# A change to a kernel

A Trainium2 kernel in raw Bass. Each change is traced through the code before it is run; then its result is given, and at the end why.

## The inputs

From the reference program:

~~~python
kernel_name = 'mk_gnn_ffn_d1_gnn_r32_57d9bd'
~~~

The reference program's inputs, by name, type and shape:

~~~text
x: float32 [3125, 256]
src: int32 [53125]
dst: int32 [53125]
edge_type_16: int32 [53125]
edge_weight1: float32 [53125, 1]
L0_gnn_weight: float32 [16, 256, 256]
L0_ffn_Wr: float32 [256, 8]
L0_ffn_br: float32 [8]
L0_ffn_W1: float32 [8, 256, 512]
L0_ffn_b1: float32 [8, 512]
L0_ffn_W2: float32 [8, 512, 256]
L0_ffn_b2: float32 [8, 256]
L0_ffn_gamma: float32 [256]
L0_ffn_beta: float32 [256]
~~~

## The kernel

This version passes the check below. Parts that the changes do not touch are left out, as marked.

~~~python
import numpy as np
import concourse.bass as bass
from concourse import mybir
from contextlib import ExitStack
F32 = mybir.dt.float32
F32R = mybir.dt.float32r
I32 = mybir.dt.int32
U32 = mybir.dt.uint32
ALU = mybir.AluOpType
ACT = mybir.ActivationFunctionType
AX = mybir.AxisListType
P = 128
N_NODES, D = 3125, 256
N_RELS = 16
N_EDGES = 53125
N_EXPERTS, D_FF, TOP_K = 8, 512, 2
LN_EPS = 1e-5
CAPACITY = float(-(-N_NODES * 5 // (4 * N_EXPERTS)))
KH = D // P
OFF = P // 2
NT = -(-(N_NODES + OFF) // P)
LAST = N_NODES + OFF - (NT - 1) * P
CHUNK = 512
NCH = -(-N_EDGES // CHUNK)
CT = CHUNK // P
TAIL = N_EDGES - (NCH - 1) * CHUNK
NO_NODE = 1 << 19
N_TILES = NCH * CT
GT = 3
NGR = -(-N_TILES // GT)
WINS = (11, 11, 12)
FARTHEST = 16
STEP = 11
WK = max(WINS) * N_RELS
GN = FARTHEST + WINS[-1]
GN_LAST = STEP + WINS[1]
RN = 3 * P
RW = RN + GN
FRONT = 32
PACE = N_NODES * GT * P / N_EDGES
def drift(g):
    return min(GN, 10 + 2 * min(g, NGR - 1 - g))
def first_node(g):
    return PACE * g - drift(g)
def last_node(g):
    return min(PACE * g + drift(g) + GN - 1, N_NODES - 1 + GN)
GROUPS_FOR = [min([g for g in range(1, NGR) if first_node(g) + OFF >= P * (t + 1)] + [NGR]) for t in range(NT)]
TILES_BEFORE = [max(0, int(last_node(g) + OFF - RN) // P + 1) if last_node(g) + OFF >= RN else 0 for g in range(NGR)]
CROSSES = [int(PACE * g + drift(g) + GN + OFF) // RN > int(max(0, first_node(g)) + OFF) // RN for g in range(NGR)]
RAW = 2
RAW_BEHIND = (1, 2, 3) + (5,) * (GT * RAW - 3)
UNITS = N_RELS * KH
PER_GROUP = 6
def plan():
    at, out = 0, []
    for g in range(NGR):
        start = at
        while at < NT * UNITS and at - start < PER_GROUP and GROUPS_FOR[at // UNITS] < g + 2 * (at < UNITS):
            at += 1
        out.append((start, at))
    out.append((at, NT * UNITS))
    return out
PLAN = plan()
FIRST_CHECK = 20
CHECK_TILE = next(t for t in range(NT) if GROUPS_FOR[t] > FIRST_CHECK + 15)
DONE_AT = [next(g for g in range(NGR + 1) if PLAN[g][1] >= (t + 1) * UNITS) for t in range(NT)]
assert all(TILES_BEFORE[g] == 0 or DONE_AT[TILES_BEFORE[g] - 1] <= g for g in range(NGR))
XBLOCKS = ((0, 3), (3, 8), (8, 14), (14, 19), (19, 23), (23, NT))
TG = 2 * P
NG = -(-NT * P // TG)
NF = D_FF // P
NQ = TOP_K * NF
NU = NQ // 2
ACOLS = NG * TG
KEYS = P * N_RELS
NEWTON = 11
KEPT_BUSY = 8
EARLY = GROUPS_FOR[0]
assert NT % 2 == 1 and NG == 13 and EARLY < DONE_AT[0]
def gnn_ffn(nc, x_in, src_in, dst_in, rel_in, norm_in, w_in, wr_in, br_in, w1_in, b1_in, w2_in, b2_in,
            gamma_in, beta_in, out):
    xn_d = nc.dram_tensor("xn_d", [NT * P - OFF, D], F32, kind="Internal").ap()
    xn_tiles = xn_d[P - OFF:, :].rearrange("(t p) d -> p t d", p=P)
    ctx = ExitStack()
    with ctx:
        base = [16512]
        def region(nbytes):
            at = base[0]
            base[0] = at + -(-nbytes // 32) * 32
            assert base[0] <= nc.sbuf_usable_end, base[0]
            return at
        def at(name, shape, dtype, offset):
            return nc.alloc_sbuf_tensor_at(name, shape, dtype, offset=offset)
        def sb(name, shape, dtype=F32):
            return at(name, shape, dtype, region(4 * int(np.prod(shape[1:]))))
        def sem(name):
            return ctx.enter_context(nc.semaphore(name))
        x = sb("x", [P, NT, D])
        acc = sb("acc", [P, KH, ACOLS])
        r_xl = region(4 * 2 * NG * D)
        xl = at("xl", [P, 2 * NG, D], F32, r_xl)
        r_check = r_xl + 4 * 16 * D
        w0 = at("w0", [P, NGR], F32, r_check)
        b1_rows = at("b1_rows", [N_EXPERTS * NF, P], F32, r_check + 576)
        fl = at("fl", [P, 2, N_TILES], F32, r_check + 1088)
        fl_row = at("fl_row", [1, 8, NGR + 1], F32, r_check + 4416)
        after_group = at("after_group", [P, GT * NGR], F32, r_check + 4416)
        first_row = at("first_row", [P, NGR], F32, r_check + 6112)
        behind = at("behind", [P, NGR], F32, r_check + 6688)
        tile_first = at("tile_first", [P, GT * NGR], F32, r_check + 8896 - 1344)
        ident = sb("ident", [P, P])
        ones = sb("ones", [P, P])
        minus_half = sb("minus_half", [P, 6])
        eps = sb("eps", [P, 6])
        gamma = sb("gamma", [P, D])
        beta = sb("beta", [P, D])
        wr = sb("wr", [P, KH, N_EXPERTS])
        b1t = sb("b1t", [P, N_EXPERTS * NF])
        b1s = sb("b1s", [P, NQ])
        mean_sum = sb("mean_sum", [P, KH, NT])
        mean = sb("mean", [P, KH])
        mean_part = sb("mean_part", [P, KH])
        rt = sb("rt", [1, 16, N_EXPERTS])
        warm = sb("warm", [1, 2])
        top_i = sb("top_i", [1, 8], U32)
        w_cols = sb("w_cols", [P, TOP_K])
        br = sb("br", [1, N_EXPERTS])
        stat1 = sb("stat1", [P, NT, 6])
        mv1 = sb("mv1", [P, NT, 2])
        ve1 = sb("ve1", [P, NT])
        rstd1 = sb("rstd1", [P, NT])
        nb1 = sb("nb1", [P, NT])
        stat2 = sb("stat2", [P, 2, 6])
        mv2 = sb("mv2", [P, 2, 2])
        half_ve = sb("half_ve", [P, 2])
        root2 = sb("root2", [P, 2])
        rec2 = sb("rec2", [P, 2])
        m2 = sb("m2", [P, 2])
        y2 = sb("y2", [P, 2])
        stat = sb("stat", [P, 2, 6])
        mv3 = sb("mv3", [P, 2, 2, 2])
        var_eps = sb("var_eps", [P, 2])
        rstd3 = sb("rstd3", [P, 2 * NG])
        r_cols = region(3 * 4 * N_TILES)
        idx_col = at("idx_col", [P, NCH, CT], I32, r_cols)
        norm_col = at("norm_col", [P, NCH, CT], F32, r_cols + 4 * N_TILES)
        key_col = at("key_col", [P, NCH, CT], F32, r_cols + 8 * N_TILES)
        place_t = sb("place_t", [1, GT * NGR], I32)
        ring_ends = sb("ring_ends", [P, 1])
        ring_ends_i = sb("ring_ends_i", [P, 1], I32)
        b2c = at("b2c", [P, D], F32, r_cols)
        b2_pair = at("b2_pair", [P, TOP_K, D], F32, r_cols + 1024)
        iota = sb("iota", [P, WK])
        place0 = sb("place0", [1, NGR], I32)
        place1 = sb("place1", [1, NGR], I32)
        flag = sb("flag", [1, 2], I32)
        fl_col = sb("fl_col", [P, 2])
        out_of_step = sb("out_of_step", [1, 1])
        norm_flat = norm_col[:].rearrange("p c j -> p (c j)")
        idx_flat = idx_col[:].rearrange("p c j -> p (c j)")
        key_flat = key_col[:].rearrange("p c j -> p (c j)")
        r_w = region(32768)
        w = at("w", [P, N_RELS, KH, D], F32, r_w)
        g_hi = at("g_hi", [P, 2, NQ, TG], F32R, r_w)
        g_lo = at("g_lo", [P, 2, NQ, TG], F32R, r_w + 16384)
        r_agg = region(53248)
        xn = at("xn", [P, NT, D], F32, r_agg)
        r_rows = r_agg + 4 * NT * D
        src_rows = at("src_rows", [NCH, CHUNK], I32, r_rows)
        rel_rows = at("rel_rows", [NCH, CHUNK], I32, r_rows + 2048)
        dst_rows = at("dst_rows", [NCH, CHUNK], I32, r_rows + 4096)
        norm_rows = at("norm_rows", [NCH, CHUNK], F32, r_rows + 6144)
        srcf_rows = at("srcf_rows", [NCH, CHUNK], F32, r_rows + 8192)
        relf_rows = at("relf_rows", [NCH, CHUNK], F32, r_rows + 10240)
        dstf_rows = at("dstf_rows", [NCH, CHUNK], F32, r_rows + 12288)
        r_meta = r_rows + 14336
        dst_col = at("dst_col", [P, NCH, CT], F32, r_meta)
        rel_col = at("rel_col", [P, NCH, CT], F32, r_meta + 1664)
        iota_i = at("iota_i", [P, WK], I32, r_meta + 3328)
        assert r_meta + 3328 + 4 * WK <= r_agg + 53248
        ring = at("ring", [P, FRONT + KH * N_RELS * RW], F32, r_agg)
        agg = ring[:, FRONT:FRONT + KH * N_RELS * RW].rearrange("p (h r n) -> p h r n", h=KH, r=N_RELS)
        agg_before = ring[:, 0:KH * N_RELS * RW].rearrange("p (h r n) -> p h r n", h=KH, r=N_RELS)
        w1_hi = at("w1_hi", [P, TOP_K, KH, D_FF], F32R, r_agg)
        w1_lo = at("w1_lo", [P, TOP_K, KH, D_FF], F32R, r_agg + 8192)
        w2_hi = at("w2_hi", [P, NQ, D], F32R, r_agg + 16384)
        w2_lo = at("w2_lo", [P, NQ, D], F32R, r_agg + 24576)
        w2_raw = at("w2_raw", [P, NQ, D], F32, r_agg + 32768)
        xs_hi = at("xs_hi", [P, 2, KH, TG], F32R, r_agg + 40960)
        xs_lo = at("xs_lo", [P, 2, KH, TG], F32R, r_agg + 45056)
        g = at("g", [P, 2, 2, TG], F32, r_agg + 49152)
        fb_agg = at("fb_agg", [P, KH, N_RELS, P], F32, r_agg)
        fb_int = at("fb_int", [P, KEYS], I32, r_agg + 16384)
        fb_iota = at("fb_iota", [P, KEYS], F32, r_agg + 24576)
        fb_sel = at("fb_sel", [P, KEYS], F32R, r_agg + 32768)
        fb_gath = at("fb_gath", [P, CT, D], F32, r_agg + 40960)
        fb_hi = at("fb_hi", [P, D], F32R, r_agg + 45056)
        fb_lo = at("fb_lo", [P, D], F32R, r_agg + 46080)
        fb_zero = at("fb_zero", [P, P], F32, r_agg + 47104)
        fb_idx = at("fb_idx", [P, CT], I32, r_agg + 47616)
        fb_stat = at("fb_stat", [P, 6], F32, r_agg + 47648)
        fb_mv = at("fb_mv", [P, 2], F32, r_agg + 47680)
        fb_row = at("fb_row", [P, D], F32, r_agg + 48128)
        fb_root = at("fb_root", [P, 3], F32, r_agg + 47712)
        r_edge = region(32768)
        gath = at("gath", [P, 4 * GT, D], F32, r_edge)
        hi = at("hi", [P, 2 * GT, D], F32R, r_edge + 12288)
        lo = at("lo", [P, 2 * GT, D], F32R, r_edge + 18432)
        sel = at("sel", [P, 2, GT, WK], F32R, r_edge + 24576)
        r_raw = r_edge + 24576 + 4 * 2 * GT * WK
        raw_stat = at("raw_stat", [P, GT * RAW, 6], F32, r_raw)
        raw_mv = at("raw_mv", [P, GT * RAW, 2], F32, r_raw + 224)
        raw_cols = at("raw_cols", [P, 6, GT * RAW], F32, r_raw + 320)
        assert r_raw + 320 + 24 * GT * RAW <= r_edge + 32768
        w1_all = at("w1_all", [P, N_EXPERTS, KH, D_FF], F32, r_edge)
        z = at("z", [P, 2, 2, D], F32, r_edge)
        o = at("o", [P, 2, 2, D], F32, r_edge + 4096)
        ps = ctx.enter_context(nc.psum_tensor("ps", [P, 8, 512], F32))
        bank = [ps[:, i, :] for i in range(8)]
        win_flat = bank[7][:, 0:N_TILES]
        x_in_sem = [sem(f"x_in{b}") for b in range(len(XBLOCKS))]
        src_here, dst_here, rel_here, norm_here = sem("src_here"), sem("dst_here"), sem("rel_here"), sem("norm_here")
        consts_in, bc_in, w_here = sem("consts_in"), sem("bc_in"), sem("w_here")
        x_zeroed, rows_filled, ident_ready = sem("x_zeroed"), sem("rows_filled"), sem("ident_ready")
        ring_zeroed = sem("ring_zeroed")
        pool_step, consts_ready = sem("pool_step"), sem("consts_ready")
        stat1_ready, mv1_ready, rstd1_ready, nb1_ready, xn_ready = (
            sem("stat1_ready"), sem("mv1_ready"), sem("rstd1_ready"), sem("nb1_ready"), sem("xn_ready"))
        xn_stored = sem("xn_stored")
        floats_ready, meta_tp, idx_ready_sem, meta_copied, dve_meta = (
            sem("floats_ready"), sem("meta_tp"), sem("idx_copied"), sem("meta_copied"), sem("dve_meta"))
        dst_ready, w0_ps, flag_cols, places_ready, keys_ready, flag_ready, tiles_placed, wraps_ready, wraps_ps = (
            sem("dst_ready"), sem("w0_ps"), sem("flag_cols"), sem("places_ready"),
            sem("keys_ready"), sem("flag_ready"), sem("tiles_placed"), sem("wraps_ready"),
            sem("wraps_ps"))
        gathered = [sem(f"gathered{k}") for k in range(4 * GT)]
        raw_stats, raw_moments, raw_root_ready, raw_nb_ready, raw_normed = (
            sem("raw_stats"), sem("raw_moments"), sem("raw_root_ready"), sem("raw_nb_ready"), sem("raw_normed"))
        hi_ready, lo_ready, sel_ready = sem("hi_ready"), sem("lo_ready"), sem("sel_ready")
        summed, carried, evacuated, crossed = sem("summed"), sem("carried"), sem("evacuated"), sem("crossed")
        transformed = sem("transformed")
        x1_ready, stat2_ready, mv2_ready, root_ready, rec_ready, m_ready, y_ready = (
            sem("x1_ready"), sem("stat2_ready"), sem("mv2_ready"), sem("root_ready"), sem("rec_ready"),
            sem("m_ready"), sem("y_ready"))
        xl_ready, xl_tp, xlt_ready = sem("xl_ready"), sem("xl_tp"), sem("xlt_ready")
        fb_const, fb_step, fb_gathered = sem("fb_const"), sem("fb_step"), [sem(f"fb_gathered{k}") for k in range(CT)]
        fb_split_hi, fb_split_lo, fb_sel_ready, fb_summed = (
            sem("fb_split_hi"), sem("fb_split_lo"), sem("fb_sel_ready"), sem("fb_summed"))
        fb_evac, fb_transformed, fb_x, fb_ln, fb_xl, fb_tp, fb_xlt, fb_keys, fb_kept, fb_closed = (
            sem("fb_evac"), sem("fb_transformed"), sem("fb_x"), sem("fb_ln"), sem("fb_xl"), sem("fb_tp"),
            sem("fb_xlt"), sem("fb_keys"), sem("fb_kept"), sem("fb_closed"))
        mean_ready, logits_ready, route, exp_done = sem("mean_ready"), sem("logits_ready"), sem("route"), sem("exp_done")
        idx_ready = sem("idx_ready")
        wr_ready, last_sum, part_ready, top_ready = sem("wr_ready"), sem("last_sum"), sem("part_ready"), sem("top_ready")
        w1_in_sem = sem("w1_in")
        w2_got = [sem(f"w2_got{e}") for e in range(TOP_K)]
        b2_got = sem("b2_got")
        wts_ready, wcol_ps, wcol_ready, b2_part, b2_ready = (
            sem("wts_ready"), sem("wcol_ps"), sem("wcol_ready"), sem("b2_part"), sem("b2_ready"))
        b1_tp, b1t_ready, b1s_ready = sem("b1_tp"), sem("b1t_ready"), sem("b1s_ready")
        w1hi_ready, w1lo_ready, w2s_ready, w2hi_ready, w2lo_ready = (
            sem("w1hi_ready"), sem("w1lo_ready"), sem("w2s_ready"), sem("w2hi_ready"), sem("w2lo_ready"))
        xshi_ready, xslo_ready = sem("xshi_ready"), sem("xslo_ready")
        ffn1_done, gelu_done, ghi_ready, glo_ready = sem("ffn1_done"), sem("gelu_done"), sem("ghi_ready"), sem("glo_ready")
        ffn2_done, xlb_ready, z_ready, stat3_ready, mv3_ready = (
            sem("ffn2_done"), sem("xlb_ready"), sem("z_ready"), sem("stat3_ready"), sem("mv3_ready"))
        rstd3_ready, zg_ready, xb_ready, o_ready = (
            sem("rstd3_ready"), sem("zg_ready"), sem("xb_ready"), sem("o_ready"))
        out_written = [sem("out_written0"), sem("out_written1")]
        PIECES = ((slice(0, P), slice(P, 2 * P), slice(2 * P, 4 * P)), (slice(0, 2 * P), slice(2 * P, 4 * P)))
        full = LAST // 16 * 16
        def tiles_of(g):
            return range(GT * g, min(GT * g + GT, N_TILES))
        def sums(g):
            return ps[:, 2 * (g % 2):2 * (g % 2) + 2, :]
        def rows_of(t):
            return LAST if t == NT - 1 else P
        block = ctx.enter_context(nc.Block())
        def nop_waits(engine):
            engine.nop(nofuse=True)
        def flat(a):
            return a.rearrange("(c e) -> c e", e=CHUNK)
        def rows_in(t0, t1):
            return x_in[t0 * P - OFF:t1 * P - OFF, :].rearrange("(t p) d -> p t d", p=P)
# ... lines 285 to 323 left out
            def store_out(gi, b):
                sp.wait_ge(o_ready, gi + 1)
                sp.dma_start(out[bass.ds(gi * TG - OFF, TG), :].rearrange("(s p) d -> p s d", p=P),
                             o[:, b, :, :]).then_inc(out_written[b], 16)
# ... lines 328 to 345 left out
        def _(pool):
            steps = [0]
            def after(ins):
                steps[0] += 1
                ins.then_inc(pool_step, 1)
                pool.wait_ge(pool_step, steps[0])
# ... lines 352 to 360 left out
            nc.gpsimd.memset(minus_half[:], -0.5)
            after(nc.gpsimd.memset(ident[:], 0.0))
            nc.gpsimd.affine_select(out=ident[:], in_=ident[:], compare_op=ALU.not_equal, fill=1.0, base=0,
                                    pattern=[[-1, P]], channel_multiplier=1).then_inc(ident_ready, 1)
            nc.gpsimd.memset(ones[:], 1.0)
            after(nc.gpsimd.iota(ring_ends_i[:], [[0, 1]], base=RN - OFF, channel_multiplier=RN))
            nc.gpsimd.tensor_copy(ring_ends[:], ring_ends_i[:])
            after(nc.gpsimd.iota(iota_i[:], [[1, WK]], base=0, channel_multiplier=0))
            nc.gpsimd.tensor_copy(iota[:], iota_i[:]).then_inc(consts_ready, 1)
            def gather(j, table):
                slot = j % (4 * GT)
                nc.gpsimd.indirect_dma_start(
                    out=gath[:, slot, :], out_offset=None, in_=table,
                    in_offset=bass.IndirectOffsetOnAxis(ap=idx_flat[:, j:j + 1], axis=0)
                ).then_inc(gathered[slot], 16)
# ... lines 376 to 419 left out
            def rstd_pool(var, out_ap, n, half, ready, step_at, count=1):
                nc.gpsimd.tensor_tensor(var_eps[:, 0:n], var, eps[:, 0:n], ALU.add).then_inc(pool_step, 1)
                pool.wait_ge(pool_step, step_at)
                nc.gpsimd.tensor_tensor(out_ap, var_eps[:, 0:n], half, ALU.pow).then_inc(ready, count)
            def add_b2(gi, n):
                cols = xl[:, bass.ds(gi * 2, n), :]
                nc.gpsimd.tensor_tensor(cols, cols, b2c[:].unsqueeze(1).to_broadcast([P, n, D]), ALU.add
                                        ).then_inc(xlb_ready, 1)
            def rstd_last(k):
                gi, s = (NG - 2, k) if k < 2 else (NG - 1, 0)
                pool.wait_ge(mv3_ready, NG - 1 + k)
                rstd_pool(mv3[:, gi % 2, s:s + 1, 1], rstd3[:, gi * 2 + s:gi * 2 + s + 1], 1, minus_half[:, 0:1],
                          rstd3_ready, base_steps + NG - 1 + k)
            def rstd_out(gi, b, n, step_at):
                pool.wait_ge(mv3_ready, gi + 1)
                rstd_pool(mv3[:, b, 0:n, 1], rstd3[:, bass.ds(gi * 2, n)], n, minus_half[:, 0:n],
                          rstd3_ready, step_at)
            def add_beta(gi, n):
                cols = x[:, bass.ds(gi * 2, n), :]
                nc.gpsimd.tensor_tensor(cols, cols, beta[:].unsqueeze(1).to_broadcast([P, n, D]), ALU.add
                                        ).then_inc(xb_ready, 1)
# ... lines 441 to 453 left out
            def step(gi, b):
                if not isinstance(gi, int) or gi + 2 < NG:
                    pool.wait_ge(ffn1_done, gi * NU + NU)
                    nc.gpsimd.tensor_copy(xs_hi[:, b, :, :], acc[:, :, bass.ds(gi * TG + 2 * TG, TG)]
                                          ).then_inc(xshi_ready, 1)
                if not isinstance(gi, int) or gi + 1 < NG:
                    add_b2(gi + 1, 1 if isinstance(gi, int) and gi + 1 == NG - 1 else 2)
                n = 1 if isinstance(gi, int) and gi == NG - 1 else 2
                add_beta(gi, n)
                rstd_out(gi, b, n, gi + (base_steps + 1))
# ... lines 464 to 475 left out
        def _(act):
# ... lines 477 to 481 left out
            def load_rows(rows, src, here):
                nc.scalar.dma_start(rows[0:cut, :], flat(src[0:cut * CHUNK])).then_inc(here, 16)
                nc.scalar.dma_start(rows[cut:end, :], flat(src[cut * CHUNK:end * CHUNK])).then_inc(here, 16)
                nc.scalar.dma_start(rows[end:NCH, 0:TAIL], src[end * CHUNK:N_EDGES].unsqueeze(0)).then_inc(here, 16)
            act.wait_ge(rows_filled, 4)
            load_rows(src_rows, src_in, src_here)
            act.wait_ge(ident_ready, 1)
            nc.scalar.activation(warm[:, 0:1], ident[0:1, 0:1], ACT.Sqrt)
            act.wait_ge(x_in_sem[1], 16)
            load_rows(dst_rows, dst_in, dst_here)
            load_rows(rel_rows, rel_in, rel_here)
            load_rows(norm_rows, norm_in.rearrange("e one -> (e one)"), norm_here)
            def tile_cols(b):
                return bank[b][:, 0:CT * NCH].rearrange("p (j c) -> p c j", j=CT)
            def ln1_block(b):
                act.wait_ge(nb1_ready, b + 1)
                for t in range(*XBLOCKS[b]):
                    nc.scalar.activation(xn[:, t, :], x[:, t, :], ACT.Identity, bias=nb1[:, t:t + 1],
                                         scale=rstd1[:, t:t + 1]).then_inc(xn_ready, 1)
# ... lines 501 to 513 left out
            def raw_root(gr):
                act.wait_ge(raw_moments, GT * gr + GT)
                cols = slice(GT * gr, GT * gr + GT)
                nc.scalar.activation(raw_cols[:, 1, cols], raw_mv[:, cols, 1], ACT.Sqrt, bias=eps[:, 0:1]
                                     ).then_inc(raw_root_ready, 1)
            def raw_rows_all(gr):
                for j in tiles_of(gr):
                    raw_rows(j)
            def raw_rows(j):
                act.wait_ge(raw_nb_ready, j // GT + 1)
                nc.scalar.activation(gath[:, j, :], gath[:, j, :], ACT.Identity, bias=raw_cols[:, 5, j:j + 1],
                                     scale=raw_cols[:, 4, j:j + 1]).then_inc(raw_normed, 1)
# ... lines 526 to 537 left out
            def evacuate(gr):
                n = GN_LAST if gr == NGR - 1 else GN
                window = sums(gr)[:, :, 0:n * N_RELS].rearrange("p h (n r) -> p h r n", r=N_RELS)
                at0 = act.value_load(place0[0:1, gr:gr + 1], min_val=0, max_val=RN - 1)
                act.wait_ge(carried if gr else summed, max(gr, 1))
                if TILES_BEFORE[gr]:
                    act.wait_ge(transformed, TILES_BEFORE[gr])
                if CROSSES[gr]:
                    at1 = act.value_load(place1[0:1, gr:gr + 1], min_val=FRONT - GN, max_val=FRONT - 1)
                    nc.scalar.activation(agg_before[:, :, :, bass.ds(at1, n)], window, ACT.Copy).then_inc(crossed, 1)
                nc.scalar.activation(agg[:, :, :, bass.ds(at0, n)], window, ACT.Copy).then_inc(evacuated, 1)
            def root(t):
                act.wait_ge(mv2_ready, t + 1)
                nc.scalar.activation(root2[:, t % 2:t % 2 + 1], mv2[:, t % 2, 1:2], ACT.Sqrt, bias=eps[:, 0:1]
                                     ).then_inc(root_ready, 1)
            def keep(t):
                act.wait_ge(xl_tp, t + 1)
                for h in range(KH):
                    nc.scalar.activation(acc[:, h, t * P:(t + 1) * P], bank[6][:, h * P:(h + 1) * P], ACT.Copy,
                                         accum_out=mean_sum[:, h, t:t + 1]).then_inc(xlt_ready, 1)
            for gr in range(NGR):
                if gr < RAW:
                    raw_root(gr)
                if gr == 1:
                    act.wait_ge(xn_stored, 16 * len(XBLOCKS) + 16)
                    raw_rows_all(1)
                    act.wait_ge(places_ready, 1)
                if 1 <= gr <= EARLY:
                    evacuate(gr - 1)
                split_hi(gr)
                for t in range(NT):
                    if gr == DONE_AT[t] + 3:
                        root(t)
                if gr > EARLY + 1:
                    evacuate(gr - 2)
                if gr == 3:
# ... lines 574 to 580 left out
            for t in range(NT):
                if DONE_AT[t] + 3 >= NGR:
                    root(t)
                if t == NT - 1:
                    nc.scalar.activation(warm[:, 0:1], ident[0:1, 0:1], ACT.Exp)
                if DONE_AT[t] + 6 >= NGR:
                    keep(t)
# ... lines 588 to 617 left out
            def w1_high(k):
                e = act.value_load(top_i[0:1, k:k + 1], min_val=0, max_val=N_EXPERTS - 1)
                for cols in PIECES[k]:
                    nc.scalar.activation(w1_hi[:, k, :, cols], w1_all[:, bass.ds(e, 1), :, cols].rearrange(
                        "p e h f -> p (e h) f"), ACT.Copy).then_inc(w1hi_ready, 1)
                chosen.append(e)
# ... lines 624 to 636 left out
            def w2_high(k):
                act.wait_ge(w2s_ready, k + 1)
                half = slice(k * NF, k * NF + NF)
                nc.scalar.activation(w2_hi[:, half, :], w2_raw[:, half, :], ACT.Copy).then_inc(w2hi_ready, 1)
            def gelu_group(gi, b, first=False, m=TG):
                for u in range(NU):
# ... lines 643 to 654 left out
                    if first and u < TOP_K:
                        w2_high(u)
            gelu_group(0, 0, first=True)
            gelu_group(1, 1)
            with act.Fori(0, 5) as i:
# ... lines 660 to 663 left out
        def _(dve):
# ... lines 665 to 667 left out
            V = nc.vector
            meta = [0]
            def after(ins):
                meta[0] += 1
                ins.then_inc(dve_meta, 1)
                dve.wait_ge(dve_meta, meta[0])
            def tile_cols(b):
                return bank[b][:, 0:CT * NCH].rearrange("p (j c) -> p c j", j=CT)
            def stats(b):
                t0, t1 = XBLOCKS[b]
                if b == 0:
                    dve.wait_ge(x_zeroed, 1)
                dve.wait_ge(x_in_sem[b], 48 if t1 == NT else 32 if b == 0 else 16)
                for t in range(t0, t1):
                    V.bn_stats(stat1[:, t, :], x[:, t, :]).then_inc(stat1_ready, 1)
                dve.wait_ge(stat1_ready, t1)
                nop_waits(dve)
                for t in range(t0, t1):
                    V.bn_aggr(mv1[:, t, :], stat1[:, t, :]).then_inc(mv1_ready, 1)
            def biases(b):
                t0, t1 = XBLOCKS[b]
                dve.wait_ge(rstd1_ready, b + 1)
                V.scalar_tensor_tensor(out=nb1[:, t0:t1], in0=mv1[:, t0:t1, 0], scalar=-1.0, in1=rstd1[:, t0:t1],
                                       op0=ALU.mult, op1=ALU.mult).then_inc(nb1_ready, 1)
# ... lines 692 to 725 left out
            def raw_biases(gr):
                cols = slice(GT * gr, GT * gr + GT)
                dve.wait_ge(raw_root_ready, gr + 1)
                after(V.reciprocal(recs[:, cols], roots[:, cols]))
                after(V.tensor_tensor(steps_to[:, cols], half_var[:, cols], recs[:, cols], ALU.mult))
                after(V.tensor_tensor(steps_to[:, cols], steps_to[:, cols], recs[:, cols], ALU.mult))
                after(V.scalar_tensor_tensor(out=rstds[:, cols], in0=steps_to[:, cols], scalar=1.5, in1=recs[:, cols],
                                             op0=ALU.add, op1=ALU.mult))
                V.scalar_tensor_tensor(out=biases_of[:, cols], in0=raw_mv[:, cols, 0], scalar=-1.0, in1=rstds[:, cols],
                                       op0=ALU.mult, op1=ALU.mult).then_inc(raw_nb_ready, 1)
# ... lines 736 to 755 left out
            def wraps():
                after(V.tensor_scalar(first_row[:], w0[:], 1.0 / N_RELS, float(N_NODES - 1), ALU.mult, ALU.min))
                V.tensor_scalar(behind[:], first_row[:], ring_ends[:, 0:1], None, ALU.is_ge).then_inc(wraps_ready, 1)
            def places():
                dve.wait_ge(wraps_ps, 1)
                pl = fl_row[:, 2, 0:NGR]
                after(V.scalar_tensor_tensor(out=pl, in0=bank[4][0:1, 0:NGR], scalar=float(-RN), in1=first_row[0:1, :],
                                             op0=ALU.mult, op1=ALU.add))
                V.tensor_scalar(place0[:], pl, float(OFF), None, ALU.add).then_inc(dve_meta, 1)
                V.tensor_scalar(place1[:], pl, float(OFF + FRONT - RN), float(FRONT - GN), ALU.add, ALU.max
                                ).then_inc(dve_meta, 1)
                meta[0] += 2
                dve.wait_ge(dve_meta, meta[0])
                dve.sem_inc(places_ready, 1)
# ... lines 770 to 826 left out
            def choose(gr):
                n = len(tiles_of(gr))
                if gr >= 2:
                    dve.wait_ge(summed, gr - 1)
                V.tensor_tensor(sel[:, gr % 2, 0:n, :], iota[:].unsqueeze(1).to_broadcast([P, n, WK]),
                                win_flat[:, GT * gr:GT * gr + n].unsqueeze(2).to_broadcast([P, n, WK]), ALU.is_equal
                                ).then_inc(sel_ready, 1)
            def split_lo(j):
                dve.wait_ge(hi_ready, j + 1)
                V.scalar_tensor_tensor(out=lo[:, j % (2 * GT), :], in0=gath[:, j % (4 * GT), :],
                                       scalar=norm_flat[:, j:j + 1], in1=hi[:, j % (2 * GT), :].bitcast(F32),
                                       op0=ALU.mult, op1=ALU.subtract).then_inc(lo_ready, 1)
            def carry(gr):
                at0 = dve.value_load(place0[0:1, gr:gr + 1], min_val=0, max_val=RN - 1)
                dve.wait_ge(summed, gr + 1)
                dve.wait_ge(evacuated, gr)
                node = sums(gr)[:, :, 0:N_RELS]
                V.tensor_tensor(node, node, agg[:, :, :, bass.ds(at0, 1)].rearrange("p h r n -> p h (r n)"), ALU.add
                                ).then_inc(carried, 1)
            def add_messages(t):
                dve.wait_ge(transformed, t + 1)
                n = rows_of(t)
                if t == CHECK_TILE:
                    V.tensor_scalar(flag[:, 0:1], bank[4 + t % 2][0:1, 384:385], 0.5, None, ALU.is_gt
                                    ).then_inc(flag_ready, 1)
                V.tensor_tensor(x[0:n, t, :], x[0:n, t, :], bank[4 + t % 2][0:n, 0:D], ALU.add).then_inc(x1_ready, 1)
            def spread(t):
                dve.wait_ge(x1_ready, t + 1)
                nop_waits(dve)
                V.bn_stats(stat2[:, t % 2, :], x[:, t, :]).then_inc(stat2_ready, 1)
            def moments(t):
                dve.wait_ge(stat2_ready, t + 1)
                nop_waits(dve)
                V.bn_aggr(mv2[:, t % 2, :], stat2[:, t % 2, :]).then_inc(mv2_ready, 1)
            def half_variance(t):
                dve.wait_ge(mv2_ready, t + 1)
                V.tensor_scalar(half_ve[:, t % 2:t % 2 + 1], mv2[:, t % 2, 1:2], -0.5, -0.5 * LN_EPS, ALU.mult, ALU.add)
            def invert(t):
                dve.wait_ge(root_ready, t + 1)
                V.reciprocal(rec2[:, t % 2:t % 2 + 1], root2[:, t % 2:t % 2 + 1]).then_inc(rec_ready, 1)
            def refine(t):
                b = slice(t % 2, t % 2 + 1)
                dve.wait_ge(rec_ready, t + 1)
                V.tensor_scalar(m2[:, b], half_ve[:, b], rec2[:, b], rec2[:, b], ALU.mult, ALU.mult).then_inc(m_ready, 1)
            def refined(t):
                b = slice(t % 2, t % 2 + 1)
                dve.wait_ge(m_ready, t + 1)
                V.scalar_tensor_tensor(out=y2[:, b], in0=m2[:, b], scalar=1.5, in1=rec2[:, b], op0=ALU.add,
                                       op1=ALU.mult).then_inc(y_ready, 1)
            def normalise(t):
                b = slice(t % 2, t % 2 + 1)
                dve.wait_ge(y_ready, t + 1)
                V.tensor_scalar(xl[:, t, :], x[:, t, :], mv2[:, t % 2, 0:1], y2[:, b], ALU.subtract, ALU.mult
                                ).then_inc(xl_ready, 1)
# ... lines 881 to 883 left out
            for gr in range(NGR):
                choose(gr)
                tiles = tiles_of(gr)
                if gr == 0:
                    raw_spread(1)
                if 1 < gr <= EARLY:
                    carry(gr - 1)
                split_lo(tiles[0])
# ... lines 892 to 909 left out
                if gr == 0:
                    raw_biases(1)
                    places()
                if gr > EARLY:
                    carry(gr - 1)
                if gr in (2, 3):
# ... lines 916 to 927 left out
            def mean_but_last():
                dve.wait_ge(xlt_ready, KH * NT)
                V.tensor_reduce(mean_part[:], mean_sum[:, :, 0:NT - 1], AX.X, ALU.add).then_inc(part_ready, 1)
# ... lines 931 to 946 left out
                def then(ins):
                    n[0] += 1
                    ins.then_inc(fb_ln, 1)
                    dve.wait_ge(fb_ln, t * (NEWTON + 3) + (n[0] + 3))
# ... lines 951 to 998 left out
            def routed(ins):
                n_route[0] += 1
                ins.then_inc(route, 1)
                dve.wait_ge(route, n_route[0])
            def token_lo(gi, b):
                dve.wait_ge(xshi_ready, gi + 1)
                V.tensor_tensor(xs_lo[:, b, :, :], acc[:, :, bass.ds(gi * TG, TG)], xs_hi[:, b, :, :].bitcast(F32),
                                ALU.subtract).then_inc(xslo_ready, 1)
# ... lines 1007 to 1009 left out
            dve.wait_ge(logits_ready, 1)
            routed(V.tensor_reduce(rt[:, 1, 0:1], bank[4][0:1, 0:N_EXPERTS], AX.X, ALU.max, negate=True))
            dve.wait_ge(exp_done, 1)
            routed(V.reciprocal(rt[:, 3, 1:2], rt[:, 3, 0:1]))
# ... lines 1014 to 1019 left out
            def w1_lo_part(k):
                e = dve.value_load(top_i[0:1, k:k + 1], min_val=0, max_val=N_EXPERTS - 1)
                for i, cols in enumerate(PIECES[k]):
                    dve.wait_ge(w1hi_ready, len(PIECES[0]) * k + i + 1)
                    V.tensor_tensor(w1_lo[:, k, :, cols], w1_all[:, bass.ds(e, 1), :, cols].rearrange(
                        "p e h f -> p (e h) f"), w1_hi[:, k, :, cols].bitcast(F32), ALU.subtract
                                    ).then_inc(w1lo_ready, 1)
# ... lines 1027 to 1029 left out
            routed(V.reciprocal(rt[:, 9, 1:2], rt[:, 9, 0:1]))
            routed(V.tensor_scalar(rt[:, 10, :], rt[:, 8, :], rt[:, 9, 1:2], None, ALU.mult))
            routed(V.max(rt[:, 11, :], rt[:, 10, :]))
            routed(V.tensor_scalar(rt[:, 12, 0:1], rt[:, 11, 0:1], -1.0, None, ALU.mult))
            w1_lo_part(1)
            dve.wait_ge(exp_done, 3)
            routed(V.reciprocal(rt[:, 14, 1:2], rt[:, 14, 0:1]))
            dve.wait_ge(consts_ready, 1)
            for k in range(TOP_K):
                routed(V.tensor_scalar(rt[:, 15, k:k + 1], rt[:, 13, k:k + 1], rt[:, 14, 1:2], None, ALU.mult))
            dve.sem_inc(wts_ready, 1)
            token_lo(1, 1)
            dve.wait_ge(wcol_ps, 1)
            V.tensor_copy(w_cols[:], bank[5][:, 16:16 + TOP_K]).then_inc(wcol_ready, 1)
            dve.wait_ge(wcol_ready, 1)
            for k in range(TOP_K):
                dve.wait_ge(w2_got[k], 16)
                half = w2_raw[:, k * NF:(k + 1) * NF, :]
                V.tensor_scalar(half, half, w_cols[:, k:k + 1], None, ALU.mult).then_inc(w2s_ready, 1)
            def gelu_lo(gi, b, u, m=TG):
                dve.wait_ge(ghi_ready, gi * NU + (u + 1))
                V.tensor_tensor(g_lo[:, b, 2 * u:2 * u + 2, 0:m], g[:, u % 2, :, 0:m],
                                g_hi[:, b, 2 * u:2 * u + 2, 0:m].bitcast(F32), ALU.subtract).then_inc(glo_ready, 1)
            def residual(gi, b, n):
                if not isinstance(gi, int) or gi >= 2:
                    dve.wait_ge(o_ready, gi - 1)
                dve.wait_ge(xlb_ready, gi + 1)
                for s in range(n):
                    dve.wait_ge(ffn2_done, gi * 2 + (s + 1 + 2))
                    V.tensor_tensor(z[:, b, s, :], bank[4 + s][:, 0:D],
                                    xl[:, bass.ds(gi * 2 + s, 1), :].rearrange("p a d -> p (a d)"), ALU.add
                                    ).then_inc(z_ready, 1)
                for s in range(n):
                    dve.wait_ge(z_ready, gi * 2 + (s + 1 + 2))
                    V.bn_stats(stat[:, s, :], z[:, b, s, :]).then_inc(stat3_ready, 1)
                dve.wait_ge(stat3_ready, gi * 2 + n)
                nop_waits(dve)
                for s in range(n):
                    last = V.bn_aggr(mv3[:, b, s, :], stat[:, s, :])
                last.then_inc(mv3_ready, 1)
            def norm_out(gi, b, n):
                dve.wait_ge(rstd3_ready, gi + 1)
                dve.wait_ge(xb_ready, gi + 1)
                for s in range(n):
                    V.scalar_tensor_tensor(out=z[:, b, s, :], in0=z[:, b, s, :], scalar=mv3[:, b, s, 0:1],
                                           in1=gamma[:], op0=ALU.subtract, op1=ALU.mult).then_inc(zg_ready, 1)
                if not isinstance(gi, int) or gi >= 2:
                    dve.wait_ge(out_written[b], gi * 8 - 8 if b else gi * 8 + 16)
                for s in range(n):
                    dve.wait_ge(zg_ready, gi * 2 + (s + 1))
                    last = V.scalar_tensor_tensor(out=o[:, b, s, :], in0=z[:, b, s, :],
                                                  scalar=rstd3[:, bass.ds(gi * 2 + s, 1)],
                                                  in1=x[:, bass.ds(gi * 2 + s, 1), :].rearrange("p a d -> p (a d)"),
                                                  op0=ALU.mult, op1=ALU.add)
                last.then_inc(o_ready, 1)
            dve.wait_ge(bc_in, 32)
            for u in range(NU):
                gelu_lo(0, 0, u)
            dve.wait_ge(b2_got, 16 * TOP_K)
            V.tensor_scalar(b2c[:], b2_pair[:, 0, :], w_cols[:, 0:1], None, ALU.mult).then_inc(b2_part, 1)
            dve.wait_ge(b2_part, 1)
            V.scalar_tensor_tensor(out=b2c[:], in0=b2_pair[:, 1, :], scalar=w_cols[:, 1:2], in1=b2c[:], op0=ALU.mult,
                                   op1=ALU.add).then_inc(b2_ready, 1)
            def step(gi, b, first=False):
                if not isinstance(gi, int) or gi + 1 < NG:
                    gelu_lo(gi + 1, 1 - b, 0)
                    gelu_lo(gi + 1, 1 - b, 1)
                if not first:
                    norm_out(gi - 1, 1 - b, 2)
                if not isinstance(gi, int) or gi + 1 < NG:
                    gelu_lo(gi + 1, 1 - b, 2)
                    gelu_lo(gi + 1, 1 - b, 3)
                if not isinstance(gi, int) or gi + 2 < NG:
                    token_lo(gi + 2, b)
                residual(gi, b, 1 if isinstance(gi, int) and gi == NG - 1 else 2)
            step(0, 0, first=True)
            step(1, 1)
            step(2, 0)
            with dve.Fori(1, 5) as i:
                step(2 * i + 1, 1)
                step(2 * i + 2, 0)
            def residual_last(k):
                gi, s = (NG - 2, k) if k < 2 else (NG - 1, 0)
                b = gi % 2
                if s == 0:
                    dve.wait_ge(o_ready, gi - 1)
                    dve.wait_ge(xlb_ready, gi + 1)
                dve.wait_ge(ffn2_done, gi * 2 + s + 3)
                V.tensor_tensor(z[:, b, s, :], bank[4 + s][:, 0:D], xl[:, gi * 2 + s, :], ALU.add).then_inc(z_ready, 1)
                dve.wait_ge(z_ready, gi * 2 + s + 3)
                V.bn_stats(stat[:, s, :], z[:, b, s, :]).then_inc(stat3_ready, 1)
                dve.wait_ge(stat3_ready, gi * 2 + s + 1)
                nop_waits(dve)
                V.bn_aggr(mv3[:, b, s, :], stat[:, s, :]).then_inc(mv3_ready, 1)
            def norm_last(k):
                gi, s = (NG - 2, k) if k < 2 else (NG - 1, 0)
                b = gi % 2
                dve.wait_ge(mv3_ready, NG - 1 + k)
                V.scalar_tensor_tensor(out=z[:, b, s, :], in0=z[:, b, s, :], scalar=mv3[:, b, s, 0:1],
                                       in1=gamma[:], op0=ALU.subtract, op1=ALU.mult).then_inc(zg_ready, 1)
                dve.wait_ge(rstd3_ready, NG - 1 + k)
                dve.wait_ge(xb_ready, gi + 1)
                dve.wait_ge(out_written[b], gi * 8 - 8 if b else gi * 8 + 16)
                dve.wait_ge(zg_ready, gi * 2 + s + 1)
                V.scalar_tensor_tensor(out=o[:, b, s, :], in0=z[:, b, s, :], scalar=rstd3[:, gi * 2 + s:gi * 2 + s + 1],
                                       in1=x[:, gi * 2 + s, :], op0=ALU.mult, op1=ALU.add).then_inc(o_ready, 1)
            gelu_lo(12, 0, 0, m=P)
            gelu_lo(12, 0, 1, m=P)
            norm_out(10, 0, 2)
            gelu_lo(12, 0, 2, m=P)
            gelu_lo(12, 0, 3, m=P)
            residual_last(0)
            norm_last(0)
            residual_last(1)
            norm_last(1)
            residual_last(2)
            norm_last(2)
        @block.tensor
        def _(pe):
            pe.sem_inc(ffn2_done, 2)
            pe.sem_inc(fb_summed, 1)
            mm = nc.tensor.matmul
            def split_product(out_ap, a_hi, a_lo, b_hi, b_lo, first, last):
                mm(out_ap, a_lo, b_hi, start=first, stop=False)
                mm(out_ap, a_hi, b_lo, start=False, stop=False)
                return mm(out_ap, a_hi, b_hi, start=False, stop=last)
            def to_columns(rows, b):
                for j in range(CT):
                    last = nc.tensor.transpose(bank[b][:, j * NCH:(j + 1) * NCH], rows[:, j * P:(j + 1) * P],
                                               ident[0:NCH, 0:NCH])
                last.then_inc(meta_tp, 1)
            pe.wait_ge(ident_ready, 1)
            pe.wait_ge(floats_ready, 1)
            to_columns(srcf_rows, 0)
            pe.wait_ge(floats_ready, 2)
            to_columns(dstf_rows, 1)
            pe.wait_ge(floats_ready, 3)
            to_columns(relf_rows, 2)
            pe.wait_ge(norm_here, 48)
            to_columns(norm_rows, 3)
            pe.wait_ge(dst_ready, 1)
            pe.wait_ge(consts_ready, 1)
            firsts = dst_col[0:1, :, :].rearrange("p c j -> p (c j)")
            mm(bank[4][:, 0:N_TILES], ones[0:1, :], firsts, start=True, stop=True)
            mm(bank[4][:, N_TILES:GT * NGR], ones[0:1, :], firsts[:, N_TILES - 1:N_TILES], start=True, stop=True
               ).then_inc(w0_ps, 1)
            pe.wait_ge(idx_ready_sem, 1)
            pe.wait_ge(meta_copied, 2)
            for b in range(4):
                mm(bank[b][:, CT * NCH:GN * N_RELS], ident[:], ident[:, 0:GN * N_RELS - CT * NCH], start=True, stop=True)
            pe.wait_ge(wraps_ready, 1)
            mm(bank[4][0:1, 0:NGR], ones[:, 0:1], behind[:], start=True, stop=True).then_inc(wraps_ps, 1)
            pe.wait_ge(tiles_placed, 1)
            def tile_places(gr):
                return [0] + [pe.value_load(place_t[0:1, j:j + 1], min_val=0, max_val=N_RELS * FARTHEST)
                              for j in tiles_of(gr)[1:]]
            def sum_group(gr, places):
                if gr >= 2:
                    pe.wait_ge(evacuated, gr - 1)
                pe.wait_ge(sel_ready, gr + 1)
                tiles = tiles_of(gr)
                for i, j in enumerate(tiles):
                    pe.wait_ge(lo_ready, j + 1)
                    first, last = i == 0, i == len(tiles) - 1
                    n = WINS[i] * N_RELS
                    cols = bass.ds(places[i], n)
                    for part in (hi, lo):
                        for h in range(KH):
                            done = mm(sums(gr)[:, h, cols], part[:, j % (2 * GT), h * P:(h + 1) * P],
                                      sel[:, gr % 2, i, 0:n], start=first and part is hi, stop=last and part is lo,
                                      skip_group_check=True)
                done.then_inc(summed, 1)
            def transform(units):
                for u in range(*units):
                    t, k = divmod(u, UNITS)
                    if k == 0:
                        pe.wait_ge(evacuated, GROUPS_FOR[t])
                        if t >= 2:
                            pe.wait_ge(x1_ready, t - 1)
                    if t == CHECK_TILE and k == 0:
                        pe.wait_ge(flag_cols, 2)
                        mm(bank[4 + t % 2][0:1, 384:385], fl_col[:, 0:1], ones[:, 0:1], start=True, stop=False)
                        mm(bank[4 + t % 2][0:1, 384:385], fl_col[0:1, 1:2], ones[0:1, 0:1], start=False, stop=True)
                    if t == 0 and k == 0:
                        pe.wait_ge(w_here, 16 * N_RELS)
                        pe.wait_ge(ring_zeroed, 2)
                    r, h = divmod(k, KH)
                    col = t * P % RN
                    n = rows_of(t)
                    done = mm(bank[4 + t % 2][0:n, 0:D], agg[:, h, r, col:col + n], w[:, r, h, :], start=k == 0,
                              stop=k == UNITS - 1)
                    if k == UNITS - 1:
                        done.then_inc(transformed, 1)
            def xl_tile(t):
                pe.wait_ge(xl_ready, t + 1)
                pe.wait_ge(xlt_ready, t * KH + KH)
                for h in range(KH):
                    last = nc.tensor.transpose(bank[6][:, h * P:(h + 1) * P], xl[:, t, h * P:(h + 1) * P], ident[:])
                last.then_inc(xl_tp, 1)
            places = tile_places(0)
            for gr in range(NGR):
                sum_group(gr, places)
                if gr < NGR - 1:
                    places = tile_places(gr + 1)
                transform(PLAN[gr])
                for t in range(NT):
                    if gr == DONE_AT[t] + 4:
                        xl_tile(t)
                if gr == 2:
                    pe.wait_ge(consts_in, 48)
                    nc.tensor.transpose(bank[6][:, 0:N_EXPERTS * NF], b1_rows[:],
                                        ident[0:N_EXPERTS * NF, 0:N_EXPERTS * NF]).then_inc(b1_tp, 1)
            for t in range(NT):
                if DONE_AT[t] == NGR:
                    transform((max(PLAN[NGR][0], t * UNITS), (t + 1) * UNITS))
                if t > 0 and DONE_AT[t - 1] + 4 >= NGR:
                    xl_tile(t - 1)
            def sum_last():
                for h in range(KH):
                    last = mm(bank[5][:, 24 + h:25 + h], xl[:, NT - 1, h * P:(h + 1) * P], ones[:, 0:1],
                              start=True, stop=True)
                last.then_inc(last_sum, 1)
            pe.wait_ge(flag_ready, 1)
            general = pe.value_load(flag[0:1, 0:1], min_val=0, max_val=1)
            pe.wait_ge(xl_ready, NT)
            sum_last()
            xl_tile(NT - 1)
            with pe.If(general):
                pe.wait_ge(fb_const, 2)
                pe.wait_ge(xlt_ready, KH * NT + KH)
                with pe.Fori(0, NT) as t:
                    pe.wait_ge(fb_xlt, t * KH + KH)
                    for b in range(8):
                        mm(bank[b], fb_zero[:], fb_iota[:, 0:512], start=True, stop=False)
                    with pe.Fori(0, NCH) as c:
                        for k in range(CT):
                            s = (t * NCH + c) * CT + k
                            pe.wait_ge(fb_sel_ready, s + 1)
                            pe.wait_ge(fb_split_lo, s + 2)
                            for part in (fb_hi, fb_lo):
                                for b in range(8):
                                    h = b // 4
                                    last = mm(bank[b], part[:, h * P:(h + 1) * P], fb_sel[:, b % 4 * 512:b % 4 * 512 + 512],
                                              start=False, stop=False)
                            last.then_inc(fb_summed, 1)
                    for b in range(8):
                        last = mm(bank[b], fb_zero[:], fb_iota[:, 0:512], start=False, stop=True)
                    last.then_inc(fb_closed, 1)
                    pe.wait_ge(fb_evac, t + 1)
                    for u in range(UNITS):
                        r, h = divmod(u, KH)
                        last = mm(bank[0][:, 0:D], fb_agg[:, h, r, :], w[:, r, h, :], start=u == 0, stop=u == UNITS - 1)
                    last.then_inc(fb_transformed, 1)
                    pe.wait_ge(fb_xl, t + 1)
                    for h in range(KH):
                        last = nc.tensor.transpose(bank[1][:, h * P:(h + 1) * P],
                                                   fb_row[:, h * P:(h + 1) * P], ident[:])
                    last.then_inc(fb_tp, 1)
                pe.wait_ge(fb_kept, NT + 1)
                sum_last()
            pe.wait_ge(wr_ready, 1)
            mm(bank[4][0:1, 0:N_EXPERTS], ones[0:1, 0:1], br[:], start=True, stop=False)
            pe.wait_ge(mean_ready, 1)
            for h in range(KH):
                last = mm(bank[4][0:1, 0:N_EXPERTS], mean[:, h:h + 1], wr[:, h, :], start=False, stop=h == KH - 1)
            last.then_inc(logits_ready, 1)
            for _ in range(KEPT_BUSY):
                mm(bank[7][:, 0:P], ident[:], ones[:], start=True, stop=True)
            pe.wait_ge(b1t_ready, 1)
            def ffn1(gi, b, m=TG):
                pe.wait_ge(xslo_ready, gi + 1)
                for u in range(NU):
                    pe.wait_ge(gelu_done, gi * NU + (u + 1))
                    for v in range(2):
                        k, f = divmod(2 * u + v, NF)
                        if isinstance(gi, int) and gi == 0:
                            pe.wait_ge(w1lo_ready, (f + 1 if f < 2 else 3) if k == 0 else 4 + f // 2)
                        for kh in range(KH):
                            cols = slice(f * P, (f + 1) * P)
                            last = split_product(bank[u][:, v * TG:v * TG + m], w1_hi[:, k, kh, cols],
                                                 w1_lo[:, k, kh, cols], xs_hi[:, b, kh, 0:m], xs_lo[:, b, kh, 0:m],
                                                 kh == 0, kh == KH - 1)
                    last.then_inc(ffn1_done, 1)
                    if isinstance(gi, int) and gi == 0 and u == NU - 2:
                        pe.wait_ge(wts_ready, 1)
                        mm(bank[5][:, 16:16 + TOP_K], ones[0:1, :], rt[:, 15, 0:TOP_K], start=True, stop=True
                           ).then_inc(wcol_ps, 1)
            def ffn2(gi, b, n):
                pe.wait_ge(glo_ready, gi * NU + (NU + 2))
                for s in range(n):
                    pe.wait_ge(z_ready, gi * 2 + (s + 1))
                    for q in range(NQ):
                        rows = slice(s * P, (s + 1) * P)
                        last = split_product(bank[4 + s][:, 0:D], g_hi[:, b, q, rows], g_lo[:, b, q, rows],
                                             w2_hi[:, q, :], w2_lo[:, q, :], q == 0, q == NQ - 1)
                    last.then_inc(ffn2_done, 1)
            ffn1(0, 0)
            ffn1(1, 1)
            pe.wait_ge(w2lo_ready, TOP_K)
            pe.wait_ge(b2_ready, 1)
            ffn2(0, 0, 2)
            with pe.Fori(0, 5) as i:
                ffn1(2 * i + 2, 0)
                ffn2(2 * i + 1, 1, 2)
                ffn1(2 * i + 3, 1)
                ffn2(2 * i + 2, 0, 2)
            ffn1(12, 0, m=P)
            ffn2(11, 1, 2)
            ffn2(12, 0, 1)
_INS = ['x', 'src', 'dst', 'edge_type_16', 'edge_weight1', 'L0_gnn_weight', 'L0_ffn_Wr', 'L0_ffn_br', 'L0_ffn_W1',
        'L0_ffn_b1', 'L0_ffn_W2', 'L0_ffn_b2', 'L0_ffn_gamma', 'L0_ffn_beta']
def build(nc, shapes):
    args = [nc.dram_tensor(f"in_{n}_dram", s, d, kind="ExternalInput").ap() for n, (s, d) in shapes.items()]
    args.append(nc.dram_tensor("out_0_dram", (N_NODES, D), F32, kind="ExternalOutput").ap())
    gnn_ffn(nc, *args)
def kernel(**inputs):
    import concourse.bacc as _bacc
    from concourse.bass_utils import run_bass_kernel_spmd as _run
    nc = _bacc.Bacc("TRN2", target_bir_lowering=False, num_devices=1)
    arrays = {f"in_{n}_dram": np.ascontiguousarray(inputs[n]) for n in _INS}
    build(nc, {n: (arrays[f"in_{n}_dram"].shape, mybir.dt.from_np(arrays[f"in_{n}_dram"].dtype)) for n in _INS})
    r = _run(nc, [arrays], core_ids=[0])
    return r.results[0]["out_0_dram"]
~~~

## The check

Each version is built for the chip and then run in the instruction-level simulator with its race detector on. The run must end, and the outputs must be finite and agree with the reference within bounds. A version can fail by a data race, a semaphore race, a deadlock, NaN or inf, wrong values, a read of memory that it has not written, or a refusal by the build. The simulator fills memory that was never written with NaN and refuses most reads of bytes that still belong to an earlier tile.

## Change 1, to the kernel above

~~~diff
--- before.py
+++ after.py
@@ -75,6 +75,8 @@
 KEYS = P * N_RELS
 NEWTON = 11
 KEPT_BUSY = 8
+WARMED = {0: 8, 1: 6, 2: 6, 3: 6, 4: 6}
+WARMED_LAST = 6
 EARLY = GROUPS_FOR[0]
 assert NT % 2 == 1 and NG == 13 and EARLY < DONE_AT[0]
 def gnn_ffn(nc, x_in, src_in, dst_in, rel_in, norm_in, w_in, wr_in, br_in, w1_in, b1_in, w2_in, b2_in,
@@ -1227,10 +1229,16 @@
                     last = nc.tensor.transpose(bank[6][:, h * P:(h + 1) * P], xl[:, t, h * P:(h + 1) * P], ident[:])
                 last.then_inc(xl_tp, 1)
             places = tile_places(0)
+            def keep_busy(n, b=5):
+                for _ in range(n):
+                    mm(bank[b][:, 0:P], ident[:], ones[:], start=True, stop=True)
             for gr in range(NGR):
+                keep_busy(WARMED.get(gr, 0))
                 sum_group(gr, places)
                 if gr < NGR - 1:
                     places = tile_places(gr + 1)
+                if gr == EARLY - 1:
+                    keep_busy(WARMED_LAST)
                 transform(PLAN[gr])
                 for t in range(NT):
                     if gr == DONE_AT[t] + 4:
@@ -1293,8 +1301,7 @@
             for h in range(KH):
                 last = mm(bank[4][0:1, 0:N_EXPERTS], mean[:, h:h + 1], wr[:, h, :], start=False, stop=h == KH - 1)
             last.then_inc(logits_ready, 1)
-            for _ in range(KEPT_BUSY):
-                mm(bank[7][:, 0:P], ident[:], ones[:], start=True, stop=True)
+            keep_busy(KEPT_BUSY, 7)
             pe.wait_ge(b1t_ready, 1)
             def ffn1(gi, b, m=TG):
                 pe.wait_ge(xslo_ready, gi + 1)
~~~

### Trace

1. Hunks in order.
   - Constants: `WARMED = {0: 8, 1: 6, 2: 6, 3: 6, 4: 6}` and `WARMED_LAST = 6`.
   - TensorE loop: new `keep_busy(n, b=5)`, fp32 matmuls of `ident` by `ones` into `bank[b][:, 0:P]`, by default PSUM bank 5. It is called before `sum_group` for gr 0 to 4, and before `transform` at `gr == EARLY - 1`. No semaphore is touched.
   - Router: the old inline loop into bank 7 becomes `keep_busy(KEPT_BUSY, 7)`.

2. Operands. `ident` and `ones` are both F32 [128, 128] in SBUF, and the output is 128 fp32 columns, 512 bytes of one 2 KiB bank. That is the exact form of the removed loop. Contraction is 128 partitions and the output has 128 partitions, so the matmul is legal.

3. Are the inputs written? TensorE has done `pe.wait_ge(ident_ready, 1)` and `pe.wait_ge(consts_ready, 1)` long before `places = tile_places(0)`. GpSimd issues `memset(ones[:], 1.0)`, then an iota whose completion it waits for, then more work up to `consts_ready`. The Trainium skill (GPSIMD Engine Reference) warns that Pool issue order is no barrier between cores. Each core, however, works through its own share in order, and an instruction completes only when all eight cores are done. A completed later iota therefore means every core has passed the memset. `mm(bank[4][:, 0:N_TILES], ones[0:1, :], ...)` also rests on that wait. Closed.

4. Does bank 5 hold an open `transform` sum during a warm call? `transform` uses `bank[4 + t % 2]`, so odd t is the danger.
   - PACE = 3125*384/53125 = 22.588; NCH = 104, N_TILES = 416, NGR = 139.
   - GROUPS_FOR[0]: `first_node(g) + 64 >= 128`. g=3 gives 67.76-16 = 51.8, too small; g=4 gives 90.35-18 = 72.4, enough. EARLY = 4.
   - GROUPS_FOR[1]: first_node must reach 192. g=9 gives 203.3-28 = 175.3; g=10 gives 225.9-28 = 197.9. It is 10.

5. PLAN by hand, UNITS = 32. For t=0 the test is 4 < g+2, so g=3 takes units 0-6, g=4 takes 6-12, g=5 to 18, g=6 to 24, g=7 to 30, g=8 to 32. For t=1 the test is 10 < g, so the first trip is g=11. DONE_AT[0] = 8. The last warm call is at gr=4, when only bank 4 carries an open sum, between units 6 and 12. Bank 5 is not begun until gr=11.

6. Can the warm matmuls' `start=True` damage the open sum in bank 4, or the window sums? The Trainium skill (PSUM) says the clear covers the bank of the output, and only that bank. Window sums live in banks 0 to 3, the open tile in bank 4, window places in bank 7. At gr=4 bank 4's bits survive, so unit 6 still accumulates. Bank 5 is later begun with `start=k == 0`, which overwrites columns 0:256 whatever the warm calls left.

7. Does another engine touch bank 5 at that time? Printed reads of it are `add_messages` at odd t, first `add_messages(1)`, behind `transformed >= 2`, the route copy of columns 16:18, `residual` and `residual_last`. All follow gr=11 on TensorE, and that engine's matmuls complete in program order, so the warm writes have landed. Printed metadata copies concern banks 0 to 3, and `places` reads bank 4. Part of the VectorE metadata code is left out; no printed TensorE write before the loop puts anything in bank 5 for it to read. Printed accesses show no collision.

8. Does the call at gr=3 upset waits? It stands after `sum_group(3)`, whose `done.then_inc(summed, 1)` is already issued. `transform` then waits `evacuated >= 4`. VectorE at gr=4 runs `carry(3)` (`summed >= 4`, `evacuated >= 3`), and ScalarE at gr=4 runs `evacuate(3)` before `split_hi(4)`. None needs a warm matmul or `sum_group(4)`. The added work waits on nothing, so no cycle appears and no semaphore count changes.

9. Registers and names. `places` for the next group is loaded before the warm matmuls and used by `bass.ds(places[i], n)` afterwards; matmuls with static addresses leave it alone. `keep_busy` is defined in the TensorE function ahead of both uses. The router call gives the same eight matmuls into bank 7, columns 0:128, in the same spot after `logits_ready`.

10. Weighing. No fault is found. The riskiest access is the warm write to bank 5 at gr=4 while tile 0 is half summed; it closes with `bank[4 + t % 2]` and the PLAN arithmetic that starts t=1 at gr=11. The remaining doubt is an unprinted VectorE or ScalarE use of bank 5 early on. The forecast is a pass.

Verdict before the run: it passes the check (chance of passing: 93 in 100).

### Result

The version passed the check. It also gave the right result on a Trainium2 chip.

## Why change 1 passed

A near version failed with a data race:

~~~text
PsumBankConflict: PSUM bank conflict (core 0): Activation READ(ps) and the earlier PE WRITE(ps) both use PSUM bank 6, partitions 0-31, and nothing orders them: the earlier instruction is PE instruction #86 and engine Activation is only synchronized with PE instructions through #80.
Prior Instruction I-11753 :  PE Matmult out=[dt.float32@ps_set+3072:[[4096, 128], [1, 128]]] in=[dt.float32@ones_61_set:[[128, 128], [1, 128]], dt.float32@ident_60_set:[[128, 128], [1, 128]]] start_tensor_calc=True stop_tensor_calc=True tile_size=(128, 128) tile_position=(0, 0) 
[cut]
~~~

From that version to this one:

~~~diff
--- before.py
+++ after.py
@@ -1230,7 +1230,7 @@
                 last.then_inc(xl_tp, 1)
             places = tile_places(0)
-            def keep_busy(n):
+            def keep_busy(n, b=5):
                 for _ in range(n):
-                    mm(bank[6][:, 0:P], ident[:], ones[:], start=True, stop=True)
+                    mm(bank[b][:, 0:P], ident[:], ones[:], start=True, stop=True)
             for gr in range(NGR):
                 keep_busy(WARMED.get(gr, 0))
@@ -1302,5 +1302,5 @@
                 last = mm(bank[4][0:1, 0:N_EXPERTS], mean[:, h:h + 1], wr[:, h, :], start=False, stop=h == KH - 1)
             last.then_inc(logits_ready, 1)
-            keep_busy(KEPT_BUSY)
+            keep_busy(KEPT_BUSY, 7)
             pe.wait_ge(b1t_ready, 1)
             def ffn1(gi, b, m=TG):
~~~

The open spot is which bank the filler matmuls write. `keep_busy(n, b=5)` has no semaphore of its own, so for gr 0 to 4 and at `gr == EARLY - 1` (gr 3) its bank must be idle, or its other uses must be ordered against the fillers and hold nothing that the fillers would spoil.

Bank 5 first serves tile 1. `GROUPS_FOR[1]` is 10, so `PLAN` begins its units at gr 11, in `bank[4 + t % 2]` with `start=k == 0`. Tile 0's open sum is in bank 4, outside the bank cleared by a filler.

The near version wrote `bank[6][:, 0:P]`. The message shows that write: offset 3072 is 6 times 512, with operands `ones` and `ident`, against an Activation read that nothing orders.

Bank 6 is used early: at `gr == 2` TensorE transposes `b1_rows` into `bank[6][:, 0:N_EXPERTS * NF]` with `b1_tp`. The reader is likely the copy to `b1t` in ScalarE's partly unprinted `if gr == 3:`, and the writer a filler after that transpose; the message does not name either line. Such a filler would also overwrite those 32 columns.

The rule is in the message and in the Trainium skill's PSUM page: two engines on one bank and quadrant must be ordered.

The trace in hindsight. The forecast was right. Steps 4 to 7 decide it: bank 5 is idle until gr 11, and its later use starts fresh. Recounting gives NGR 139, EARLY 4, DONE_AT[0] 8 and a first tile-1 group of 11, as stated. Step 8's waits also hold.

Step 5 is false in "between units 6 and 12": the call at gr=4 stands before `transform(PLAN[4])`, so units 0 to 5 are done and unit 6 is next. Step 6 has this right, and the finding is unaffected. Step 10's "half summed" is wrong for the same reason: 6 of tile 0's 32 units are done at that call.

Step 7 speaks of "printed metadata copies", but the copies are left out; only the transposes into banks 0 to 3 and the `tile_cols` helpers are printed. Step 7 left open an unprinted early use of bank 5; the pass with the race detector settles it for the simulator. The chip run gave a right result, though one run does not prove that no collision is possible.

To carry over. When filler matmuls without a semaphore are added to a TensorE loop, list every use of their PSUM bank by any engine during those trips, one-off transposes and their readers included, and recount when the bank's next accumulation begins.
